# A change to a kernel

A Trainium2 kernel in Tile. Each change is traced through the code before it is run; then its result is given, and at the end why.

## The inputs

From the reference program:

~~~python
kernel_name = 'mk_seq_preln_d4_jaxref_r8_2dfd1f'
~~~

The reference program's inputs, by name, type and shape:

~~~text
L0_attn_x: float32 [4, 1024, 128]
L0_attn_Wq: float32 [128, 128]
L0_attn_Wk: float32 [128, 128]
L0_attn_Wv: float32 [128, 128]
L0_attn_Wb: float32 [128, 8]
L0_attn_ln_w: float32 [128]
L0_attn_ln_b: float32 [128]
L0_ffn_W1: float32 [128, 512]
L0_ffn_b1: float32 [512]
L0_ffn_quantum_phases: float32 [512]
L0_ffn_quantum_weights_real: float32 [512]
L0_ffn_quantum_weights_imag: float32 [512]
L0_ffn_W2: float32 [512, 128]
L0_ffn_b2: float32 [128]
L1_attn_W_Q: float32 [128, 128]
L1_attn_W_KV: float32 [128, 256]
L1_attn_W1: float32 [128, 128]
L1_attn_b1: float32 [128]
L1_attn_W2: float32 [128, 128]
L1_attn_b2: float32 [128]
L1_ffn_gate_w: float32 [128, 8]
L1_ffn_gate_b: float32 [8]
L1_ffn_expert_w: float32 [8, 128, 128]
L1_ffn_expert_b: float32 [8, 128]
L2_attn_Wq: float32 [128, 128]
L2_attn_bq: float32 [128]
L2_attn_Wk: float32 [128, 128]
L2_attn_bk: float32 [128]
L2_attn_Wv: float32 [128, 1024]
L2_attn_bv: float32 [1024]
L2_attn_gamma: float32 [128]
L2_attn_beta: float32 [128]
L2_ffn_W_r: float32 [128, 128]
L2_ffn_W_k: float32 [128, 128]
L2_ffn_W_v: float32 [128, 128]
L2_ffn_mu_r: float32 [128]
L2_ffn_mu_k: float32 [128]
L3_attn_q_w: float32 [128, 128]
L3_attn_k_w: float32 [128, 128]
L3_attn_v_w: float32 [128, 128]
L3_attn_out_w: float32 [128, 128]
L3_attn_out_b: float32 [128]
L3_ffn_w_gate: float32 [8, 128]
L3_ffn_w1: float32 [8, 128, 64]
L3_ffn_w2: float32 [8, 64, 128]
L3_ffn_w3: float32 [8, 128, 64]
L3_ffn_sw1: float32 [128, 128]
L3_ffn_sw2: float32 [128, 128]
L3_ffn_sw3: float32 [128, 128]
L3_ffn_expert_bias: float32 [8]
~~~

## The kernel

This version passes the check below. Parts that the changes do not touch are left out, as marked.

~~~python
import math
from contextlib import ExitStack
import concourse.bass as bass
import concourse.tile as tile
from concourse import mybir
from concourse._compat import with_exitstack
from concourse.masks import make_identity
F32 = mybir.dt.float32
AF = mybir.ActivationFunctionType
ALU = mybir.AluOpType
AX = mybir.AxisListType
PSUM = bass.MemoryType.PSUM
P = 128
NB, SEQ, D = 4, 1024, 128
TPB = SEQ // P
NT = NB * TPB
# ... lines 17 to 20 left out
class Net:
    def __init__(self, ctx, tc, w, out):
# ... lines 23 to 25 left out
        self.const = ctx.enter_context(tc.tile_pool(name="const", bufs=1))
        self.x = self.const.tile([P, NT, D], F32, tag="x", name="x")
        self.xnT = self.const.tile([P, NB * SEQ], F32, tag="xnT", name="xnT")
        self.ident = self.const.tile([P, P], F32, tag="ident", name="ident")
        make_identity(nc, self.ident)
        self.ones = self.const.tile([P, P], F32, tag="ones", name="ones")
        nc.vector.memset(self.ones, 1.0)
        self.eps = self.const.tile([P, 1], F32, tag="eps", name="eps")
        nc.vector.memset(self.eps, EPS)
        self.st0 = self.const.tile([P, NB, TPB, 6], F32, tag="st0", name="st0")
        self.sums = self.const.tile([P, 2, NB, TPB], F32, tag="sums", name="sums")
# ... lines 37 to 41 left out
    def load(self, tag, src, shape):
        t = self.const.tile(shape, F32, tag=tag, name=tag)
        self.nc.sync.dma_start(t, src)
        return t
# ... lines 46 to 57 left out
    def tok(self, t, n=P):
        return self.xnT[:, t * P : t * P + n]
# ... lines 60 to 72 left out
    def layernorm(self, twice=None):
        tc = self.tc
        with tc.tile_pool(name="ln", bufs=2) as pool, tc.tile_pool(name="ln_ps", bufs=4, space=PSUM) as ps:
# ... lines 76 to 79 left out
    def ln_batch(self, pool, ps, b, twice=None):
# ... lines 81 to 141 left out
    def ln_scale(self, pool, ps, b, by, twice=None):
# ... lines 143 to 145 left out
        for n in range(TPB // 4):
            tp = ps.tile([P, 4, P], F32, tag="tp", name="tp")
# ... lines 148 to 155 left out
    def add_bias(self, t, bias):
        xs = self.x[:, t : t + 4, :]
        self.nc.gpsimd.tensor_add(xs, xs, bias.unsqueeze(1).to_broadcast([P, 4, D]))
    def add_four(self, t, ps):
        xs = self.x[:, t : t + 4, :]
# ... lines 161 to 170 left out
    def l0_attn(self):
        nc, tc = self.nc, self.tc
        wkvb, wq, ln_w, ln_b = self.l0
        H, HD, C = 8, 16, 32
        NS, LAG = SEQ // C, 15
        PARTS = (1, 4, 8, 12, 16, 20, 24, 28, 31)
        mm = nc.tensor.matmul
        tok = self.xnT.rearrange("p (c r) -> p c r", r=P)
        with ExitStack() as c_:
# ... lines 180 to 196 left out
            vk = one.tile([P, NS, H, 2 * HD], F32, tag="vk", name="vk")
            beta = one.tile([P, NS, H], F32, tag="beta", name="beta")
            rn = one.tile([P, NS, H], F32, tag="rn", name="rn")
# ... lines 200 to 205 left out
            nc.vector.tensor_copy(pick, self.ident.rearrange("p (j v) -> p j v", j=4)[:, :, 0:HD])
            for S in Ss:
                nc.vector.tensor_scalar_mul(
                    S.rearrange("p g b (j v) -> p (g b) j v", j=4),
                    self.ident.rearrange("p (j v) -> p j v", j=4)[:, :, HD:].unsqueeze(1).to_broadcast([P, 2 * NB, 4, HD]),
# ... lines 211 to 224 left out
            above = one.tile([P, C, C], F32, tag="above", name="above")
# ... lines 226 to 232 left out
            def spread(a):
                return a.unsqueeze(2).to_broadcast([P, H, HD])
            with tc.tile_pool(name="dnl", bufs=NB) as ln, tc.tile_pool(name="dnp", bufs=3, space=PSUM) as pp_, tc.tile_pool(
                name="dnx", bufs=2, space=PSUM
            ) as ps:
                st = [self.stats(ln, self.x[:, b * TPB : (b + 1) * TPB, :], TPB) for b in range(NB)]
                for i in range(TPB):
                    c4 = slice(4 * i, 4 * i + 4)
                    tp = ps.tile([P, NB, P], F32, tag="tp", name="tp")
                    for b in range(NB):
                        xn = ln.tile([P, D], F32, tag="xn", name="xn")
                        self.norm(ln, xn, self.x[:, b * TPB + i, :], *st[b], i)
                        nc.tensor.transpose(tp[:, b, :], xn, self.ident)
                    nc.scalar.copy(
                        tok[:, c4].rearrange("p c (b t) -> p b c t", b=NB), tp.rearrange("p b (c t) -> p b c t", c=4)
                    )
                    for c in (4 * i, 4 * i + 2):
                        c2 = slice(c, c + 2)
                        pp = pp_.tile([P, 2, 512], F32, tag="pp", name="pp")
                        for j in range(2):
                            mm(pp[:, j, 0:264], lhsT=tok[:, c + j], rhs=wkvb, start=True, stop=True)
                        sg = two.tile([P, 2, 136], F32, tag="sg", name="sg")
                        nc.scalar.activation(sg, pp[:, :, 128:264], AF.Sigmoid)
                        v = two.tile([P, 256], F32, tag="pr", name="v", bufs=4).rearrange("p (c d) -> p c d", c=2)
                        nc.vector.tensor_mul(v, pp[:, :, 128:256], sg[:, :, 0:128])
                        nc.scalar.copy(vk[:, c2, :, 0:HD], pp[:, :, 0:128].rearrange("p c (h d) -> p c h d", h=H))
                        nc.vector.tensor_copy(beta[:, c2, :], sg[:, :, 128:136])
                        sh = [P, 2, H, HD]
                        nc.gpsimd.tensor_mul(
                            vk[:, c2, :, HD:], v.rearrange("p c (h d) -> p c h d", h=H),
                            sg[:, :, 128:136].unsqueeze(3).to_broadcast(sh),
                        )
                        sq = two.tile([P, 256], F32, tag="pr", name="sq", bufs=4).rearrange("p (c h d) -> p c h d", c=2, h=H)
# ... lines 266 to 273 stand in the diff
            psm = c_.enter_context(tc.tile_pool(name="dnm", bufs=2, space=PSUM))
            c_.enter_context(tc.manual_schedule())
            sp = psp.tile([P, 2, NB, 64], F32, tag="sp", name="sp")
            z = ups[0].rearrange("p a b -> p (a b)")
# ... lines 278 to 286 stand in the diff
                for g in range(2):
                    for j in range(4):
                        hr = slice(32 * j, 32 * j + 32)
                        mm(sc[:, j, g * P : g * P + P], lhsT=w[hr, g, :], rhs=r[hr, g, :], start=True, stop=True)
                return sc.rearrange("p j (g t) -> p j g t", g=2)
            def flip(c):
                kn = kns[c % len(kns)]
                nc.gpsimd.tensor_mul(kn[:, :, 0:HD], vk[:, c, :, 0:HD], spread(rn[:, c, :]))
                nc.gpsimd.tensor_mul(vk[:, c, :, 0:HD], kn[:, :, 0:HD], spread(beta[:, c, :]))
                tp = ptp.tile([P, 2, 2, P], F32, tag="tp", name="tp")
                for i, t in enumerate((kn, vk[:, c])):
                    for g in range(2):
                        nc.tensor.transpose(
                            tp[:, i, g, :], t[:, 4 * g : 4 * g + 4, :].rearrange("p a b -> p (a b)"), self.ident
                        )
                yield
                kt = two.tile([P, 2, P], F32, tag="kt", name="kt", bufs=LAG + 1)
                nc.scalar.copy(kt, tp[:, 0])
                bt = two.tile([P, 2, P], F32, tag="bt", name="bt", bufs=3)
                nc.scalar.copy(bt, tp[:, 1])
                kT[c] = (kt, bt)
            def gram(c):
                kt, bt = kT[c]
                sc = score(kt, bt, 0)
                yield
                kk = two.tile([P, H, P], F32, tag="kk", name="kk")
                nc.scalar.copy(kk.rearrange("p (j g) t -> p j g t", g=2), sc)
                for b in range(NB):
                    r = slice(C * b, C * b + C)
# ... lines 316 to 319 left out
            def solve(n, part):
# ... lines 321 to 324 left out
                for j in range(PARTS[part], PARTS[part + 1]):
                    yield
                    sh = [P, j, C - 1 - j]
                    pr = two.tile([P, 256], F32, tag="pr", name="pr", bufs=4)
                    pv = pr[:, 0 : sh[1] * sh[2]].rearrange("p (a b) -> p a b", a=sh[1])
                    nc.vector.tensor_mul(
                        pv, T[:, 0:j, j : j + 1].to_broadcast(sh), L[:, j : j + 1, j + 1 :].to_broadcast(sh)
                    )
                    yield
# ... lines 334 to 338 left out
            def by_turns(runs):
                while runs:
                    runs = [r for r in runs if next(r, self) is not self]
                    yield
            def fetch(c):
                tb = tbs[c % len(tbs)]
                for b in range(NB):
                    r = slice(C * b, C * b + C)
                    nc.sync.dma_start(tb[r, :, r], td[c, b].rearrange("h s t -> s h t"))
            def query(n, g):
                if g == 0:
                    qs[n] = two.tile([P, 4, 2, P], F32, tag="qp", name="qp")
                pq = ptp.tile([P, 2, 2, P], F32, tag="tp", name="pq").rearrange("p a b c -> p (a b c)")
                mm(
                    pq, lhsT=wqp[:, 4 * g : 4 * g + 4, :].rearrange("p a b -> p (a b)"),
                    rhs=tok[:, 4 * n : 4 * n + 4], start=True, stop=True,
                )
                nc.scalar.copy(qs[n][:, :, g, :], pq.rearrange("p (c t) -> p c t", c=4))
# ... lines 357 to 380 left out
            def of(n):
                return self.x.rearrange("p (b t) d -> p t b d", b=NB)[:, n]
            def reload(n):
                o = two.tile([P, NB, D], F32, tag="on", name="on", bufs=3)
# ... lines 385 to 398 left out
            def norm(n):
                o, mv, rs = outs.pop(n)
                nc.vector.reciprocal(rs, rs)
                for b in range(NB):
                    nc.vector.scalar_tensor_tensor(o[:, b, :], o[:, b, :], mv[:, b, 0:1], ln_w, ALU.subtract, ALU.mult)
                    xs = of(n)[:, b, :]
# ... lines 405 to 413 left out
            for slot in range(-LAG - 1, NS + 4):
                c = slot
                n, part = divmod(slot + 10, 4)
                cut = by_turns([solve(n - i, part + 4 * i) for i in (1, 0) if 0 <= n - i < NS // 4])
                run = 0 <= c < NS
                ahead = []
                if 0 <= c + 2 < NS:
                    fetch(c + 2)
                for _ in cut:
# ... lines 423 to 428 left out
                if 0 <= c + LAG + 1 < NS:
                    ahead.append(flip(c + LAG + 1))
                if 0 <= c + LAG < NS:
                    ahead.append(gram(c + LAG))
                for step in ahead:
                    next(step)
# ... lines 435 to 438 left out
                for step in ahead[0:1]:
                    next(step, None)
# ... lines 441 to 443 left out
                for step in ahead[1:]:
                    next(step, None)
                if slot - 2 in reloads:
                    root(reloads.index(slot - 2))
                if run:
# ... lines 449 to 454 left out
                    if c + 1 < NS:
                        for j in range(4):
                            r, d = slice(32 * j, 32 * j + HD), slice(HD * j, HD * j + HD)
                            nc.scalar.copy(Ss[(c + 1) % 2][r, :, :, d], sp[r, :, :, d])
                new = apply(c + 1) if 0 <= c + 1 < NS else None
                if run:
# ... lines 461 to 468 left out
                    nc.scalar.copy(ot, oT)
                if new is not None:
                    wus[c + 1] = wu = two.tile([P, 2, P], F32, tag="wu", name="wu")
                    nc.scalar.copy(wu, new)
                if 0 <= c + 2 < NS:
# ... lines 474 to 477 left out
                if run:
# ... lines 479 to 482 left out
                        mm(
                            op[:, g, :], lhsT=ot[:, g, :], rhs=pick.rearrange("p j v -> p (j v)"),
                            start=False, stop=True, skip_group_check=True,
                        )
# ... lines 487 to 492 stand in the diff
                    moments(reloads.index(slot - 1))
                if slot - 2 in reloads:
                    norm(reloads.index(slot - 2))
                if slot - 3 in reloads:
                    next_moments(reloads.index(slot - 3))
    def l0_ffn_load(self):
        W2 = self.w["L0_ffn_W2"]
        self.f0 = dict(
            W1=self.mat("L0_ffn_W1"),
            W2=self.load("L0_ffn_W2", W2.rearrange("(c p) d -> p c d", p=P), [P, 4, D]),
# ... lines 503 to 506 left out
    def turns(self, pool, r, shape):
        nc = self.nc
        n = pool.tile(shape, F32, tag="rnd", name="rnd")
        nc.vector.tensor_scalar(n, r, MAGIC, MAGIC, ALU.add, ALU.subtract)
        nc.vector.tensor_sub(r, r, n)
    def l0_ffn(self, behind):
# ... lines 513 to 516 left out
        with ExitStack() as c_:
# ... lines 518 to 522 left out
            ph = c_.enter_context(tc.tile_pool(name="f0h", bufs=3, space=PSUM))
# ... lines 524 to 528 left out
            def angles():
                nc.vector.tensor_scalar_mul(ang[:, 1, :], f["th"], INV)
                nc.vector.tensor_scalar(ang[:, 2, :], f["th"], INV, 0.25, ALU.mult, ALU.add)
                nc.vector.scalar_tensor_tensor(ang[:, 0, :], f["b1"], 0.1, f["th"], ALU.mult, ALU.add)
# ... lines 533 to 539 left out
            def chunk(n):
                act = two.tile([P, NF, 512], F32, tag="act", name="act")
                for c in range(NF):
                    hp = ph.tile([P, 512], F32, tag="hp", name="hp")
                    nc.tensor.matmul(
                        hp, lhsT=f["W1"][:, c * P : (c + 1) * P], rhs=self.tok(4 * n, 512), start=True, stop=True
# ... lines 546 to 551 left out
                    nc.vector.scalar_tensor_tensor(s, s, co[:, c : c + 1], hp, ALU.mult, ALU.add)
# ... lines 553 to 563 left out
            self.ln_combine(few, self.st0, self.sums[:, 0], self.sums[:, 1])
# ... lines 565 to 593 left out
    def l1_attn(self):
# ... lines 595 to 627 left out
        with tc.tile_pool(name="l1o", bufs=2) as two, tc.tile_pool(name="l1q", bufs=2, space=PSUM) as ps:
            tp = ps.tile([P, D], F32, tag="one", name="tp", bufs=1)
# ... lines 630 to 632 left out
            wp = ps.tile([P, D], F32, tag="one", name="wp", bufs=1)
# ... lines 634 to 636 left out
            b2p = ps.tile([1, D], F32, tag="two", name="b2p", bufs=1)
# ... lines 638 to 640 left out
            bp = ps.tile([P, D], F32, tag="two", name="bp", bufs=1)
# ... lines 642 to 665 left out
    def l1_rounds(self, keep, kT, vT, mask):
# ... lines 667 to 672 left out
        NC = SEQ // CH
        mm = nc.tensor.matmul
        bad = keep.tile([1, 1], mybir.dt.int32, tag="bad", name="bad")
        with ExitStack() as c_:
            one = c_.enter_context(tc.tile_pool(name="rdc", bufs=1))
            two = c_.enter_context(tc.tile_pool(name="rd", bufs=2))
            php = c_.enter_context(tc.tile_pool(name="rdh", bufs=2, space=PSUM))
            pyp = c_.enter_context(tc.tile_pool(name="rdy", bufs=1, space=PSUM))
            ptr = c_.enter_context(tc.tile_pool(name="rdt", bufs=2, space=PSUM))
# ... lines 682 to 694 left out
            class Chunk:
                ident = self.ident
# ... lines 697 to 702 left out
                    self.all = two.tile([P, ITERS + 2, 2, P], F32, tag="all", name="all", bufs=3)
# ... lines 704 to 709 left out
                def k_rows(self):
                    tp = sq(php, "hp")
# ... lines 712 to 868 left out
            tp = ptr.tile([1, NC * 6], F32, tag="tr", name="cp")
# ... lines 870 to 884 left out
    def l1_steps(self, kT, vT):
# ... lines 886 to 889 left out
        with tc.tile_pool(name="stc", bufs=1) as one, tc.tile_pool(name="st", bufs=2) as two, tc.tile_pool(
# ... lines 891 to 902 left out
    def l1_step(self, ps, sb, k, v):
# ... lines 904 to 909 left out
        def step(w, u):
# ... lines 911 to 924 left out
        rp = ps.tile([NB, 4, P], F32, tag="rp", name="rp")
# ... lines 926 to 954 left out
        nc, E = self.nc, 8
# ... lines 956 to 965 left out
        nc.vector.tensor_reduce(r, g, axis=AX.X, op=ALU.max)
        nc.vector.tensor_sub(g, g, rb)
        nc.scalar.activation(g, g, AF.Exp)
        nc.vector.tensor_reduce(r, g, axis=AX.X, op=ALU.add)
# ... lines 970 to 972 left out
    def l1_ffn(self):
        nc, tc = self.nc, self.tc
        gw, gb, ew = self.f1
        E, OWN = 8, 5
        with ExitStack() as c:
# ... lines 978 to 985 left out
            ps = c.enter_context(tc.tile_pool(name="f1p", bufs=2, space=PSUM))
# ... lines 987 to 1011 left out
            def tile_of(t, g):
                xs = self.x[:, t, :]
                eps = []
                for h in range(2):
                    ep = ps.tile([P, 4, D], F32, tag="ep", name="ep", bufs=3)
                    nc.tensor.matmul(
                        ep.rearrange("p a b -> p (a b)"), lhsT=self.tok(t),
                        rhs=ew[:, 4 * h : 4 * h + 4, :].rearrange("p a b -> p (a b)"), start=True, stop=True,
                    )
                    eps.append(ep)
                sc = two.tile([P, E - OWN, D], F32, tag="sc", name="sc")
                for e in range(OWN, E):
                    nc.scalar.mul(sc[:, e - OWN, :], eps[e // 4][:, e % 4, :], g[:, e : e + 1])
                for e in range(OWN):
                    nc.vector.scalar_tensor_tensor(xs, eps[e // 4][:, e % 4, :], g[:, e : e + 1], xs, ALU.mult, ALU.add)
                for e in range(OWN, E):
                    nc.gpsimd.tensor_add(xs, xs, sc[:, e - OWN, :])
# ... lines 1029 to 1045 left out
    def attentions(self):
# ... lines 1047 to 1049 left out
        TURNS = 2 * TPB
        LAG = 11
# ... lines 1052 to 1060 left out
        with ExitStack() as c:
# ... lines 1062 to 1067 left out
            nc.vector.tensor_reduce(wvs, a2["wv"].rearrange("p (d j) -> p d j", j=8), axis=AX.X, op=ALU.add)
            row = one.tile([1, P], F32, tag="row", name="row")
            nc.vector.tensor_reduce(row, a2["bv"].rearrange("p (d j) -> p d j", j=8), axis=AX.X, op=ALU.add)
            vp = sm.tile([P, P], F32, tag="sm", name="vp")
            nc.tensor.matmul(vp, lhsT=self.ones[0:1, :], rhs=row, start=True, stop=True)
# ... lines 1073 to 1077 left out
            M = NB * (two_.G + three.G)
            ends = M * TURNS + LAG + 1
            md = dram.tile([M, 2, 4, 4, P], F32, tag="md", name="md")
            ones = one.tile([1, 4, 32], F32, tag="ones1", name="ones1")
            nc.gpsimd.memset(ones, 0.0)
            nc.gpsimd.memset(ones[:, :, ONE : ONE + 1], 1.0)
            cp = sm.tile([P, 1], F32, tag="sm", name="cp")
            nc.tensor.matmul(
                cp, lhsT=ones.rearrange("p a b -> p (a b)"), rhs=self.ones[0:1, 0:1], start=True, stop=True
            )
            col = one.tile([P, 1], F32, tag="onec", name="onec")
            nc.vector.tensor_copy(col, cp)
            w1 = self.f0["W1"]
# ... lines 1091 to 1096 stand in the diff
            nc.vector.tensor_scalar_mul(wh, wvf, 0.5)
            kring = [one.tile([P, SEQ], F32, tag=f"k{i}", name=f"k{i}") for i in range(3)]
            qring = [one.tile([P, SEQ], F32, tag=f"q{i}", name=f"q{i}") for i in range(3)]
            zero = one.tile([8, 256], F32, tag="zero", name="zero")
            vring = [one.tile([P, TPB * 16, 32], F32, tag=f"v{i}", name=f"v{i}") for i in range(2)]
# ... lines 1102 to 1104 left out
            def ready(i):
                nc.gpsimd.memset(qring[i], 0.0)
                nc.scalar.copy(kring[i], col.to_broadcast([P, SEQ]))
# ... lines 1108 to 1116 left out
            state = [dict(q=qring[m % 3], k=kring[m % 3]) for m in range(M)]
            batch = [dict() for _ in range(2 * NB)]
            for m, st in enumerate(state):
# ... lines 1120 to 1125 left out
            def pair(name):
                return [pap.tile([P, 512], F32, tag="pa", name=name) for _ in range(2)]
# ... lines 1128 to 1134 left out
            def turned(name, src):
                ps = pair(name)
                for i in range(TPB):
                    nc.tensor.transpose(ps[i // 4][:, i % 4 * P : i % 4 * P + P], src(i), self.ident)
                return ps
            def value(n):
                ba = batch[n]
                L, b = ba["L"], ba["b"]
                pv = products("pv", lambda i: self.tok(b * TPB + i), L.wv)
# ... lines 1144 to 1146 left out
                nc.scalar.copy(v[0], pv[0])
# ... lines 1148 to 1150 left out
                row = vrow.rearrange("p (h d) -> p h d", h=L.H).unsqueeze(1).to_broadcast([P, 4, L.H, L.HD])
                v4, p4 = ([t.rearrange("p (i h) d -> p i h d", h=L.H) for t in ts] for ts in (v, pv))
                nc.gpsimd.tensor_add(v4[0], v4[0], row)
                if n < 2:
                    nc.scalar.copy(v[1], pv[1])
# ... lines 1156 to 1158 left out
            def project(n, name):
# ... lines 1160 to 1164 left out
                for i in range(2):
                    nc.tensor.matmul(pp[i], lhsT=w_, rhs=self.tok(b * TPB + 4 * i, 512), start=True, stop=True)
                lo, hi = halves(t)
                if col_ is None:
                    nc.scalar.copy(lo, pp[0])
# ... lines 1170 to 1308 left out
            def at(turn, rnd, what, *args):
                jobs.setdefault((turn, rnd), []).append((what, args))
# ... lines 1311 to 1319 left out
            def heads(n):
                ba = batch[n]
                b, H, HD = ba["b"], 8, 16
                xs = self.x[:, b * TPB : (b + 1) * TPB, :]
                o, sums = ba["o"], ba["s"][0:H]
                rec = two.tile([P, TPB, 16], F32, tag="rec", name="rec")[:, :, 0:H]
                def weights():
                    tp = [t.rearrange("p (r h) -> p r h", r=4) for t in pair("tp")]
# ... lines 1328 to 1332 left out
                def turn():
                    ov = o.rearrange("p (s r) -> p r s", r=8)
                    tp = turned("tp2", lambda r: ov[:, r, :])
# ... lines 1336 to 1344 left out
            def mixed_heads(n):
                ba = batch[n]
                b, H, HD = ba["b"], 16, 8
                o, sums, corr = ba["o"], ba["s"], ba["corr"]
                xs = self.x[:, b * TPB : (b + 1) * TPB, :]
# ... lines 1350 to 1353 left out
                def weights():
                    tp = [t.rearrange("p (i h) -> p i h", i=4) for t in pair("tp")]
# ... lines 1356 to 1361 left out
                def turn():
                    tp = turned("tp2", lambda i: o[:, i * P : i * P + P])
# ... lines 1364 to 1368 left out
                def back():
                    tp = [t.rearrange("p (i d) -> p i d", i=4) for t in turned("tp3", lambda i: att[:, i, :])]
# ... lines 1371 to 1415 left out
            def flip(b, key):
                tp = turned("lt", lambda i: key["xn"][:, i, :])
# ... lines 1418 to 1440 left out
            def receptance(key):
                rp = products("rp", lambda i: key["mr"][:, i * P : i * P + P], wr)
# ... lines 1443 to 1460 left out
            def mix_in(b, key, half):
                xs = self.x[:, b * TPB + 4 * half : b * TPB + 4 * half + 4, :]
# ... lines 1463 to 1502 left out
            for m in range(M):
                t = m * TURNS
# ... lines 1505 to 1510 left out
                if m + 1 < M:
                    for name in ("k", "q"):
                        at(t + (9 if m else 3), 1, spread, m + 1, name)
                at(t + LAG + TURNS + 1, 1, collect, m)
            for i in range(2):
                at((three.first - 2 + 2 * i) * TURNS + LAG + 5, 1, sums_last, i)
# ... lines 1517 to 1520 left out
            for i, (what, args) in enumerate(((project, (1, "k")), (project, (1, "q")), (value, (1,)))):
                at(6 + i, 1, what, *args)
            for i, (what, args) in enumerate(((ready_v, (0,)), (ready_m, ()), (ready, (1,)), (ready, (2,)), (ready_v, (1,)))):
                at(i, 1, what, *args)
            def logits(b):
                pg = bank("pg")[:, 0 : TPB * 8]
                for i in range(TPB):
                    nc.tensor.matmul(
                        pg[:, 8 * i : 8 * i + 8], lhsT=self.tok(b * TPB + i), rhs=self.f3["gate"], start=True, stop=True
# ... lines 1530 to 1545 left out
            ranking = self.route(scratch, 0, 3 * TPB)
            def advance(steps):
                for _ in range(steps):
                    next(ranking, None)
            for b in range(NB - 1):
# ... lines 1551 to 1554 left out
                at(u + 4, 1, variance, key)
                at(u + 5, 1, newton, key)
                at(u + 6, 1, rows, b, key, range(4))
                at(u + 7, 1, rows, b, key, range(4, 8))
                at(u + 11, 1, flip, b, key)
# ... lines 1560 to 1565 stand in the diff
                    flows[n] = self.shared(
                        n, lambda: pap.tile([P, 512], F32, tag="pa", name="sh"),
                        lambda: two.tile([P, 4, 512], F32, tag="es", name="es", bufs=3)[:, 0, :],
                    )
                next(flows[n], None)
            for i, (n, step) in enumerate(
# ... lines 1572 to 1580 stand in the diff
            t = 0
            while t < ends or jobs:
                w = t - LAG
                scans, weighs = t < M * TURNS, 0 <= w < M * TURNS
                do(t, 0)
                if scans and not weighs:
                    scan_alone(t // TURNS, t % TURNS)
                elif weighs:
                    for half in range(2):
                        js = (2 * half, 2 * half + 1)
                        if scans:
                            exps = weigh(w // TURNS, w % TURNS, js, [bank(), bank()])
                            score, reduce = scan(t // TURNS, t % TURNS, 1 - half)
# ... lines 1594 to 1597 left out
                        elif half == 0:
                            banks = [bank(), bank()] + pair("pe")
                            weigh(w // TURNS, w % TURNS, range(4), banks)()
                if 1 <= w <= M * TURNS:
                    gather((w - 1) // TURNS, (w - 1) % TURNS, not scans)
# ... lines 1603 to 1617 left out
            wq=self.mat("L3_attn_q_wT"), wk=self.mat("L3_attn_k_wT"), wv=self.mat("L3_attn_v_wT"),
            wo=self.mat("L3_attn_out_wT"), bo=self.spread("L3_attn_out_b"),
        )
    def l3_ffn_load(self):
        nc = self.nc
# ... lines 1623 to 1631 stand in the diff
    def route(self, alloc, t0, n):
        nc, v, E = self.nc, self.nc.vector, 8
        own = slice(t0, t0 + n)
        g = self.score[:, own, :]
        r = alloc("gr", [P, n])
        rb = r.unsqueeze(2).to_broadcast([P, n, E])
# ... lines 1638 to 1642 left out
        v.tensor_reduce(r, g, axis=AX.X, op=ALU.max)
        v.tensor_sub(g, g, rb)
        nc.scalar.activation(g, g, AF.Exp)
        yield
        v.tensor_reduce(r, g, axis=AX.X, op=ALU.add)
        yield
        v.reciprocal(r, r)
        yield
        v.tensor_mul(g, g, rb)
        yield
        v.tensor_add(s, g, self.f3["bias"].unsqueeze(1).to_broadcast([P, n, E]))
        yield
        two = s.rearrange("p t (g two) -> p t g two", two=2)
        v.tensor_add(gs, two[:, :, :, 0], two[:, :, :, 1])
        yield
        def against(c, s, n_):
            for i in range(n_):
                for q, op in ((slice(0, i), ALU.is_ge), (slice(i + 1, n_), ALU.is_gt)):
                    if q.stop > q.start:
                        sh = [P, n, q.stop - q.start]
                        v.tensor_tensor(c[:, :, i, q], s[:, :, q], s[:, :, i : i + 1].to_broadcast(sh), op)
                        yield
        yield from against(c4, gs, 4)
        v.tensor_reduce(keep, c4, axis=AX.X, op=ALU.add)
        yield
        v.tensor_scalar(keep, keep, 2.0, None, ALU.is_lt)
        yield
        v.tensor_scalar(off, keep, 1.0, BIG, ALU.subtract, ALU.mult)
        yield
        sh = [P, n, 4, 2]
        v.tensor_mul(two, two, keep.unsqueeze(3).to_broadcast(sh))
        yield
        v.tensor_add(two, two, off.unsqueeze(3).to_broadcast(sh))
        yield
        yield from against(c8, s, E)
        v.tensor_reduce(rank, c8, axis=AX.X, op=ALU.add)
        yield
        for j in range(2):
            v.tensor_scalar(self.hot[:, own, j, :], rank, float(j), None, ALU.is_equal)
            yield
        for j in range(2):
            v.tensor_mul(tmp, self.hot[:, own, j, :], g)
            yield
            v.tensor_reduce(self.wt[:, own, j], tmp, axis=AX.X, op=ALU.add)
            yield
    def shared(self, n, bank, room):
        nc, f = self.nc, self.f3
        gp, up = bank(), bank()
        nc.tensor.matmul(gp, lhsT=f["s1"], rhs=self.tok(4 * n, 512), start=True, stop=True)
        nc.tensor.matmul(up, lhsT=f["s3"], rhs=self.tok(4 * n, 512), start=True, stop=True)
        yield
        s = room()
        nc.scalar.activation(s, gp, AF.Tanh, scale=0.5)
        nc.vector.scalar_tensor_tensor(s, s, 1.0, gp, ALU.add, ALU.mult)
        nc.vector.tensor_mul(s, up, s)
        yield
        op = bank()
        for i in range(4):
            nc.tensor.matmul(op[:, i * P : i * P + P], lhsT=s[:, i * P : (i + 1) * P], rhs=self.s2h, start=True, stop=True)
        yield
        xs = self.x[:, 4 * n : 4 * n + 4, :]
        nc.vector.tensor_add(xs, op.rearrange("p (i d) -> p i d", i=4), xs)
    def l3_ffn(self):
        nc, tc, f = self.nc, self.tc, self.f3
        E, HID, Q = 8, 64, NT * 2 // 4
        hot, wt = self.hot, self.wt
        with ExitStack() as c:
            one = c.enter_context(tc.tile_pool(name="f3c", bufs=1))
# ... lines 1711 to 1731 stand in the diff
            past = one.tile([P, NT * 2, E + 1], F32, tag="past", name="past")
# ... lines 1733 to 1794 stand in the diff
            def onehot(eng, q):
                eng.tensor_mul(
                    z[:, q : q + 8], span[:, q : q + 8].unsqueeze(3).to_broadcast(sh),
                    hot.rearrange("p t j e -> p (t j) e")[:, q : q + 8].unsqueeze(2).to_broadcast(sh),
# ... lines 1799 to 1852 stand in the diff
                nc.tensor.matmul(
                    po, lhsT=hT[:, g * E : (g + 1) * E], rhs=f["w2"][:, g, :], start=g == 0, stop=g == E - 1
                )
            nc.vector.tensor_add(self.x[0:E, 0, :], po, self.x[0:E, 0, :])
    def run(self):
# ... lines 1858 to 1861 left out
        self.const = self.ctx.enter_context(tc.tile_pool(name="const2", bufs=1))
# ... lines 1863 to 1870 left out
        for sl in (slice(TPB, 2 * TPB), slice(2 * TPB, 3 * TPB), slice(3 * TPB, 4 * TPB), slice(1, TPB), slice(0, 1)):
# ... lines 1872 to 1901 left out
~~~

## The check

Each version is built for the chip and then run in the instruction-level simulator with its race detector on. The run must end, and the outputs must be finite and agree with the reference within bounds. A version can fail by a data race, a semaphore race, a deadlock, NaN or inf, wrong values, a read of memory that it has not written, or a refusal by the build. The simulator fills memory that was never written with NaN and refuses most reads of bytes that still belong to an earlier tile. Tile gives a tile its slot at its first write; tiles of one tag take their slots in the order in which the code first writes them, while other ready work may be reordered; a deadlock over slots is found when the kernel is built.

## Change 1, to the kernel above

~~~diff
--- before.py
+++ after.py
@@ -266,8 +266,9 @@
                         nc.gpsimd.tensor_mul(sq, vk[:, c2, :, 0:HD], vk[:, c2, :, 0:HD])
                         nc.vector.tensor_reduce(rn[:, c2, :], sq, axis=AX.X, op=ALU.add)
                 nc.scalar.activation(rn, rn, AF.Sqrt)
-                nc.vector.tensor_scalar_max(rn, rn, 1e-12)
-                nc.vector.reciprocal(rn, rn)
+                for cs in (slice(0, 4), slice(4, NS)):
+                    nc.vector.tensor_scalar_max(rn[:, cs, :], rn[:, cs, :], 1e-12)
+                    nc.vector.reciprocal(rn[:, cs, :], rn[:, cs, :])
             psc = c_.enter_context(tc.tile_pool(name="dns", bufs=1, space=PSUM))
             ptp = c_.enter_context(tc.tile_pool(name="dnt", bufs=1, space=PSUM))
             psp = c_.enter_context(tc.tile_pool(name="dnu", bufs=1, space=PSUM))
@@ -278,9 +279,6 @@
             for g in range(2):
                 mm(sp[:, g].rearrange("p a b -> p (a b)"), lhsT=z[:, 0:P], rhs=z, start=g == 0, stop=True, skip_group_check=True)
             kT, qs, Ls, Ts, late = {}, {}, {}, {}, {}
-            for t in range(0, NT, 4):
-                xs = self.x[:, t : t + 4, :]
-                nc.vector.tensor_add(xs, xs, ln_b.unsqueeze(1).to_broadcast([P, 4, D]))
             wide = psc.tile([P, 4, 512], F32, tag="sc", name="wide")
             def score(w, r, use):
                 sc = wide[:, :, 2 * P * use : 2 * P * use + 2 * P]
@@ -487,6 +485,8 @@
                     o = two.tile([P, D], F32, tag="o", name="o")
                     nc.scalar.copy(o, op.rearrange("p g d -> p (g d)"))
                     nc.sync.dma_start(od[:, c * C : (c + 1) * C, :], o)
+                if 0 <= slot < TPB:
+                    nc.gpsimd.tensor_add(of(slot), of(slot), ln_b.unsqueeze(1).to_broadcast([P, NB, D]))
                 if slot in reloads:
                     reload(reloads.index(slot))
                 if slot - 1 in reloads:
@@ -1091,6 +1091,7 @@
             self.score = w1[:, 0 : NT * 8].rearrange("p (t e) -> p t e", e=8)
             self.wt = w1[:, NT * 8 : NT * 10].rearrange("p (t j) -> p t j", j=2)
             self.s2h = w1[:, NT * 10 : NT * 10 + D]
+            self.early = w1[:, NT * 10 + D : NT * 10 + D + 8]
             self.hot = self.f0["W2"].rearrange("p c (a j e) -> p (c a) j e", j=2, e=8)
             nc.vector.tensor_scalar_mul(self.s2h, self.f3["s2"], 0.5)
             wh = one.tile([P, D], F32, tag="wh", name="wh")
@@ -1560,6 +1561,11 @@
                 at(u + 12, 1, logits, b)
             for i in range(12):
                 at(M * TURNS + i, 1, advance, 4)
+            def early_counts():
+                nc.vector.tensor_reduce(
+                    self.early, self.hot[:, 0 : 3 * TPB].rearrange("p t j e -> p e (t j)"), axis=AX.X, op=ALU.add
+                )
+            at(M * TURNS + 11, 1, early_counts)
             flows = {}
             def shared(n, step):
                 if n not in flows:
@@ -1572,9 +1578,8 @@
                 ((0, 0), (1, 0), (0, 1), (0, 2), (1, 1), (2, 0), (0, 3), (1, 2), (2, 1), (1, 3))
             ):
                 at(ends, 1, shared, n, step)
-            for i, (n, step) in ((1, (2, 2)), (3, (3, 0)), (5, (3, 1)), (5, (2, 3)), (7, (3, 2))):
+            for i, (n, step) in ((1, (2, 2)), (3, (2, 3))):
                 at(ends + 3 + i, 1, shared, n, step)
-            self.flow3 = flows
             def do(t, rnd):
                 for what, args in jobs.pop((t, rnd), ()):
                     what(*args)
@@ -1623,9 +1628,12 @@
         w13 = self.const.tile([D, 8, 2, 64], F32, tag="w13", name="w13")
         nc.sync.dma_start(w13[:, :, 0, :], self.w["L3_ffn_w1"].rearrange("e d h -> d e h"))
         nc.sync.dma_start(w13[:, :, 1, :], self.w["L3_ffn_w3"].rearrange("e d h -> d e h"))
+        w2 = self.const.tile([P, 8, D], F32, tag="w2d", name="w2d")
+        for i in range(2):
+            nc.sync.dma_start(w2[64 * i : 64 * i + 64], self.w["L3_ffn_w2"].rearrange("e h d -> h e d"))
         self.f3 = dict(
             gate=self.mat("L3_ffn_w_gateT"), w13=w13,
-            w2=self.load("L3_ffn_w2", self.w["L3_ffn_w2"].rearrange("e h d -> h e d"), [64, 8, D]),
+            w2=w2,
             s1=self.mat("L3_ffn_sw1T"), s2=self.mat("L3_ffn_sw2T"), s3=self.mat("L3_ffn_sw3T"),
             bias=self.spread("L3_ffn_expert_bias"),
         )
@@ -1711,21 +1719,43 @@
             two = c.enter_context(tc.tile_pool(name="f3", bufs=2))
             ps = c.enter_context(tc.tile_pool(name="f3p", bufs=2, space=PSUM))
             c.enter_context(tc.manual_schedule())
-            flows = self.flow3
-            def shared(n, step):
-                if n not in flows:
-                    flows[n] = self.shared(
-                        n, lambda: ps.tile([P, 512], F32, tag="sh", name="sh", bufs=3),
-                        lambda: two.tile([P, 512], F32, tag="s", name="s"),
-                    )
-                next(flows[n], None)
+            def shared(n):
+                gu = ps.tile([P, 2, 512], F32, tag="rp", name="gu")
+                for i, w in enumerate(("s1", "s3")):
+                    nc.tensor.matmul(gu[:, i, :], lhsT=f[w], rhs=self.tok(4 * n, 512), start=True, stop=True)
+                yield
+                s = two.tile([P, 512], F32, tag="s", name="s")
+                v = two.tile([P, 512], F32, tag="v", name="v")
+                nc.scalar.activation(s, gu[:, 0, :], AF.Silu)
+                nc.scalar.copy(v, gu[:, 1, :])
+                nc.gpsimd.tensor_mul(s, s, v)
+                yield
+                op = ps.tile([P, 4, P], F32, tag="sh", name="op")
+                for i in range(4):
+                    nc.tensor.matmul(op[:, i, :], lhsT=s[:, i * P : (i + 1) * P], rhs=f["s2"], start=True, stop=True)
+                yield
+                nc.scalar.copy(v, op.rearrange("p i d -> p (i d)"))
+                xs = self.x[:, 4 * n : 4 * n + 4, :]
+                nc.gpsimd.tensor_add(xs, xs, v.rearrange("p (i d) -> p i d", i=4))
+                yield
             def go(gen, steps):
                 for _ in range(steps):
                     next(gen, None)
+            def hold():
+                gu = ps.tile([P, 4, P], F32, tag="sh", name="hold")
+                nc.tensor.matmul(
+                    gu.rearrange("p i d -> p (i d)"), lhsT=self.ones, rhs=self.tok(0, 512), start=True, stop=True
+                )
             def space(tag, shape):
                 return one.tile(shape, F32, tag="rk" + tag, name="rk" + tag)
+            tiny = one.tile([P, 1], F32, tag="tiny", name="tiny")
+            nc.scalar.activation(tiny, self.eps, AF.Sqrt)
             z = one.tile([P, NT * 2, E, E], F32, tag="z", name="z")
             rows = one.tile([P, NT, 2], F32, tag="ri", name="rows")
+            xp = one.tile([P, E, 2, E, E], F32, tag="xp", name="xp")
+            nc.gpsimd.memset(xp, 0.0)
+            for g in range(E):
+                nc.gpsimd.tensor_copy(xp[:, g, :, g, :], self.xnT[:, 0:E].unsqueeze(1).to_broadcast([P, 2, E]))
             nc.gpsimd.iota(
                 rows, pattern=[[2 * P, NT], [1, 2]], base=0, channel_multiplier=2, allow_small_or_imprecise_dtypes=True
             )
@@ -1733,62 +1763,70 @@
             nc.gpsimd.memset(past[:, :, 0:1], 1.0)
             sums = one.tile([P, 4, 4 + E], F32, tag="part", name="sums")
             nc.gpsimd.memset(sums, 0.0)
-            xp = one.tile([P, 15 * E], F32, tag="xp", name="xp")
-            nc.gpsimd.memset(xp, 0.0)
-            nc.gpsimd.tensor_copy(xp[:, 7 * E : 8 * E], self.xnT[:, 0:E])
             b = NB - 1
             self.ln_sums(two, b)
             by = self.ln_moments(two, b)
-            shared(3, 3)
-            pu = ps.tile([E * E, P], F32, tag="pd", name="pu", bufs=1)
+            pu = ps.tile([P, P], F32, tag="pd", name="pu", bufs=1)
             for g in range(E):
                 nc.tensor.matmul(
-                    pu, lhsT=xp[:, (7 - g) * E : (15 - g) * E], rhs=f["w13"][:, g, :, :].rearrange("p a b -> p (a b)"),
+                    pu, lhsT=xp[:, g].rearrange("p k a b -> p (k a b)"), rhs=f["w13"][:, g, :, :].rearrange("p a b -> p (a b)"),
                     start=g == 0, stop=g == E - 1,
                 )
-            u = one.tile([E * E, P], F32, tag="u", name="u")
+            parts = {n: shared(n) for n in range(3, 8)}
+            go(parts[3], 1)
+            u = one.tile([P, P], F32, tag="u", name="u")
             nc.vector.tensor_copy(u, pu)
-            shared(4, 0)
+            hold()
             xn = one.tile([P, TPB, D], F32, tag="xn", name="xn")
             self.ln_rows(xn, b, by)
             for n in range(2):
-                tp = ps.tile([P, 4, P], F32, tag="zp", name="tp")
+                tp = ps.tile([P, 4, P], F32, tag="sh", name="tp")
                 for i in range(4):
                     nc.tensor.transpose(tp[:, i, :], xn[:, 4 * n + i, :], self.ident)
                 if n:
                     nc.vector.tensor_copy(self.tok(b * TPB + 4 * n, 512), tp.rearrange("p a b -> p (a b)"))
                 else:
                     nc.scalar.copy(self.tok(b * TPB + 4 * n, 512), tp.rearrange("p a b -> p (a b)"))
-            shared(4, 1)
+            nc.scalar.activation(tiny, self.eps, AF.Exp)
             pg = ps.tile([P, TPB, E], F32, tag="pd", name="pg", bufs=1)
             for i in range(TPB):
                 nc.tensor.matmul(pg[:, i, :], lhsT=self.tok(b * TPB + i), rhs=f["gate"], start=True, stop=True)
             nc.vector.tensor_copy(self.score[:, b * TPB :, :], pg)
             ranking = self.route(space, b * TPB, TPB)
             go(ranking, 1)
-            shared(4, 2)
-            shared(5, 0)
-            shared(4, 3)
-            shared(5, 1)
-            go(ranking, 14)
-            shared(5, 2)
-            shared(6, 0)
-            shared(5, 3)
-            shared(6, 1)
+            go(parts[4], 1)
+            go(parts[3], 1)
+            go(parts[4], 1)
+            go(parts[3], 1)
+            go(parts[5], 1)
+            go(parts[4], 1)
+            go(parts[5], 1)
+            go(parts[3], 1)
+            go(parts[6], 1)
+            go(parts[5], 1)
+            go(parts[6], 1)
+            go(parts[4], 1)
+            go(parts[7], 1)
+            go(parts[6], 1)
+            go(parts[7], 1)
+            go(parts[5], 1)
+            hold()
             go(ranking, 100)
-            shared(6, 2)
-            shared(7, 0)
-            nc.vector.tensor_reduce(sums[:, 0, 4:], hot.rearrange("p t j e -> p e (t j)"), axis=AX.X, op=ALU.add)
+            nc.vector.tensor_reduce(
+                sums[:, 0, 4:], hot[:, b * TPB :].rearrange("p t j e -> p e (t j)"), axis=AX.X, op=ALU.add
+            )
+            nc.vector.tensor_add(sums[:, 0, 4:], sums[:, 0, 4:], self.early)
             for i in range(3):
                 nc.vector.tensor_add(sums[:, i + 1, 4:], sums[:, i, 4:], sums[:, i, 4 - (1 << i) : 4 - (1 << i) + E])
             ends = ps.tile([P, E], F32, tag="pd", name="ends", bufs=1)
             nc.tensor.matmul(ends, lhsT=self.ones, rhs=sums[:, 3, 4:], start=True, stop=True)
-            shared(7, 1)
+            go(parts[7], 1)
+            for _ in range(2):
+                hold()
             nc.vector.tensor_tensor(
                 past[:, :, 1:], rows.rearrange("p t j -> p (t j)").unsqueeze(2).to_broadcast([P, NT * 2, E]),
                 ends.unsqueeze(1).to_broadcast([P, NT * 2, E]), ALU.is_ge,
             )
-            shared(7, 2)
             span = one.tile([P, NT * 2, E], F32, tag="span", name="span")
             nc.vector.tensor_sub(span, past[:, :, 0:E], past[:, :, 1:])
             sh = [P, 8, E, E]
@@ -1799,54 +1837,58 @@
                 )
             wf = wt.rearrange("p t j -> p (t j)")
             zTs, sgs = {}, {}
+            flips = ps.tile([P, 2, 2, P], F32, tag="zp", name="zp", bufs=1)
             def turn(q):
-                zp = ps.tile([E * E, 4, P], F32, tag="zp", name="zp")
-                for i in range(4):
-                    nc.tensor.transpose(
-                        zp[:, i, :], z[:, 4 * q + i, :, :].rearrange("p a b -> p (a b)"), self.ident
-                    )
-                zTs[q] = zT = two.tile([E * E, 4, P], F32, tag="zT", name="zT")
+                zp = flips[:, q % 2]
+                for m in range(2):
+                    n = 4 * q + 2 * m
+                    nc.tensor.transpose(zp[:, m, :], z[:, n : n + 2, :, :].rearrange("p n a b -> p (n a b)"), self.ident)
+                zTs[q] = zT = two.tile([P, 2, P], F32, tag="zT", name="zT")
                 nc.scalar.copy(zT, zp)
             def pick(q):
-                rp = ps.tile([P, 4, 2, HID], F32, tag="rp", name="rp")
+                rp = ps.tile([P, 2, 512], F32, tag="rp", name="rp")
+                rp = rp[:, :, 0 : 4 * HID].rearrange("p k (m a) -> p k m a", m=2)
                 zT = zTs.pop(q)
-                for i in range(4):
-                    nc.tensor.matmul(
-                        rp[:, i, :, :].rearrange("p a b -> p (a b)"), lhsT=zT[:, i, :], rhs=u, start=True, stop=True
-                    )
-                ri = two.tile([P, 4, 2 * HID], F32, tag="rr", name="ri_")
+                for m in range(2):
+                    for k in range(2):
+                        r = slice(HID * k, HID * k + HID)
+                        nc.tensor.matmul(rp[:, k, m, :], lhsT=zT[r, m, :], rhs=u[r, :], start=True, stop=True)
+                ri = two.tile([P, 2, 2, 2 * HID], F32, tag="rr", name="ri_")
                 nc.vector.tensor_mul(
-                    ri, rp.rearrange("p i a b -> p i (a b)"),
-                    wf[:, 4 * q : 4 * q + 4].unsqueeze(2).to_broadcast([P, 4, 2 * HID]),
+                    ri, rp,
+                    wf[:, 4 * q : 4 * q + 4].rearrange("p (m k) -> p k m", k=2).unsqueeze(3).to_broadcast([P, 2, 2, 2 * HID]),
                 )
-                sgs[q] = sg = two.tile([P, 4, HID], F32, tag="sg", name="sg", bufs=3)
-                nc.scalar.activation(sg, ri[:, :, 0:HID], AF.Silu)
-                nc.gpsimd.tensor_mul(sg, sg, ri[:, :, HID:])
+                sgs[q] = sg = two.tile([P, 2, 2, HID], F32, tag="sg", name="sg", bufs=4)
+                nc.scalar.activation(sg, ri[:, :, :, 0:HID], AF.Silu)
+                nc.gpsimd.tensor_mul(sg, sg, ri[:, :, :, HID:])
             onehot(nc.vector, 0)
-            onehot(nc.gpsimd, 8)
-            ph = ps.tile([HID, E * E], F32, tag="pd", name="ph", bufs=1)
+            onehot(nc.gpsimd, 16)
+            onehot(nc.vector, 8)
+            onehot(nc.gpsimd, 24)
+            ph = ps.tile([P, E * E], F32, tag="pd", name="ph", bufs=1)
             def gathered(q):
                 sg = sgs.pop(q)
-                for i in range(4):
-                    n = 4 * q + i
-                    nc.tensor.matmul(
-                        ph, lhsT=sg[:, i, :], rhs=z[:, n, :, :].rearrange("p a b -> p (a b)"),
-                        start=n == 0, stop=n == NT * 2 - 1,
-                    )
-            for k in range(Q + 3):
+                for m in range(2):
+                    for k in range(2):
+                        n = 4 * q + 2 * m + k
+                        nc.tensor.matmul(
+                            ph[HID * k : HID * k + HID, :], lhsT=sg[:, k, m, :],
+                            rhs=z[:, n, :, :].rearrange("p a b -> p (a b)"), start=n < 2, stop=n >= NT * 2 - 2,
+                        )
+            for k in range(Q + 4):
                 if k < Q:
                     turn(k)
-                    if k % 2 == 0 and k < Q - 4:
-                        onehot(nc.gpsimd, 4 * k + 16)
                 if 1 <= k <= Q:
                     pick(k - 1)
-                if k == 1:
-                    shared(7, 3)
-                if k >= 3:
-                    gathered(k - 3)
-                if k == 0:
-                    shared(6, 3)
-            hT = one.tile([HID, E * E], F32, tag="hT", name="hT")
+                if k in (2, 4, 6, 8):
+                    onehot(nc.vector, 4 * k + 24)
+                if k in (2, 4):
+                    go(parts[4 + k // 2], 1)
+                if k == 6:
+                    go(parts[7], 1)
+                if k >= 4:
+                    gathered(k - 4)
+            hT = one.tile([P, E * E], F32, tag="hT", name="hT")
             nc.vector.tensor_copy(hT, ph)
             po = ps.tile([E, D], F32, tag="pd", name="po", bufs=1)
             for g in range(E):
~~~

### Trace

1. Hunks in order.
- H1: max and reciprocal on `rn` split into chunks 0:4 and 4:32.
- H2: the VectorE loop adding `ln_b` to `x` is removed.
- H3: a GpSimd add of `ln_b` to `of(slot)` for slots 0..7.
- H4: `self.early` is a view of `W1` columns `NT*10+D` onward, 8 wide.
- H5: `early_counts` reduces `hot[:, 0:24]` into `early` at turn `M*TURNS+11`.
- H6: shared group 3 leaves the attention schedule; `flow3` is dropped.
- H7: `w2` becomes [128, 8, D], loaded twice.
- H8: new `shared` (PSUM tags `rp` [P,2,512], `sh`; SBUF `s`, `v`), `hold`, `tiny`, 5-D `xp`.
- H9: `pu`, `u` become [P,P]; `tp` moves to `sh`; new `go` order; counts in two parts.
- H10: `flips` (tag `zp`, bufs=1), paired `turn`, row-tiled `pick`, column-tiled `gathered`, new `onehot` schedule, `hT` [P,64].

2. H1. The slices cover NS = 32 chunks once each, with the same operations. Closed.

3. H2/H3. `of(n)` is tile n of each batch; slots 0..7 times 4 batches give all 32 tiles once. Addition into `xs` in `norm` commutes with it. Does a statistic of `x` see a tile before `ln_b`? `next_moments` runs at `slot - 3 in reloads`. Group n needs chunks 4n..4n+3 stored, so its reload falls at slot 4n+3 or later, after slot n. The `reloads` list itself is left out. No PSUM operand reaches GpSimd here.

4. H4/H5. `early` spans columns 448..456 of a W1 that is 512 wide (four blocks of P); `s2h` ends at 448. Is `hot[:, 0:24]` complete when `early_counts` reads it? Yields in `route`: five up to the bias add, one for `gs`; `against(4)` gives 6, since i=0 and i=3 each lose one slice; reduce, `keep`, `off`, mul, add give 5; `against(8)` gives 14; `rank` 1; `hot` 2. Total 6+6+5+14+1+2 = 34 steps to write both `hot` halves. Twelve `advance(4)` calls give 48, and the job list appends `early_counts` after the last advance at the same key. The read follows the write; all 40 steps finish too.

5. H6. In attention: group 0 has steps 0..3, group 1 steps 0..3, group 2 steps 0,1 then 2,3. Four `next` calls finish the old generator. Group 3 now runs wholly in `l3_ffn`, so no token group is added twice or missed: 0..2 there, 3..7 here.

6. PSUM banks in `f3p`: `rp` 4 KiB × 2 = 4 banks, `sh` 2 KiB × 2 = 2, `pd` 1, `zp` 2·2·128·4 = 2 KiB = 1. Total 8, exactly full. `ln_sums` and `ln_moments` receive only `two`. SBUF growth: `xp` 4096 − 480 bytes, `v` 4 KiB, one more `sg` 1 KiB; `zT` halves. `w2` keeps 4 KiB per partition. The total cannot be formed.

7. Steps per part. Part 3: four calls. Part 4: four. Part 5: four. Part 6: three, then k=4 (`4+2`) gives the fourth; k=2 calls part 5 a fifth time, which ends harmlessly through `next(gen, None)`. Part 7: two, one after `ends`, the fourth at k=6. All finish. Parts 6 and 7 read `tok` of batch 3, written by the copies before them. `xp` reads `xnT[:, 0:8]`, batch 0, written in attention. Silu(g)·u times `s2` equals (tanh(g/2)+1)·g·u times `s2h`. In `shared`, GpSimd touches only `s`, `v`, `x`.

8. Slot order, tag `rp` (2): gu3 is freed at step 2 of part 3, before gu5 is written; gu4 before gu6; gu5 before gu7. Clear.

9. Tag `sh` (2): hold, tp0, tp1, op3, op4 (both live), then op3 is copied out; op5 is allocated in `go(parts[5])` before part 4's last step. At that point op3 is free and op4 live, so op5 takes op3's slot. Then op4 is copied out, op6 written, op5 copied out, hold, op7. Op6 stays live until k=4 and op7 until k=6.

10. After op7 come two `hold()` calls, each allocating tag `sh`. Both slots belong to op6 and op7. The first hold matmul needs op6 released, which needs `nc.scalar.copy(v, op...)` of part 6, coded at k=4. Under `tc.manual_schedule()` the code's order is taken per engine; the Trainium skill page "TensorE: Matmul & The Clock Gate" says matmuls start in program order, and ScalarE's queue is strict FIFO. On ScalarE, the copy of op6 stands behind `nc.scalar.copy(zT, zp)` of `turn(0)`, which needs transposes queued on TensorE behind the hold. That is a cycle: hold → copy op6 → copy zT0 → transpose → hold.

11. Test of the count in step 7. Calls on part 6 in the list: "go(parts[6], 1)" appears after part 3's last, after part 5's third, after part 7's first: three calls, so op6 is written and not read. `4 + k // 2` at k=2 is 5, at k=4 is 6. Part 5's calls: after part 3's third, after part 4's third, after part 6's first, and last before `hold()`: four. The count stands. Part 7: two in the list, the third after `ends` writes op7. Both `sh` slots are held at the two holds.

12. A similar point lies earlier, on `v` and `s` (2 slots). `v` of part n lives to step 4. v3 and v4 are written, then part 5's step 2 writes v5 before part 3's step 4. On ScalarE, `nc.scalar.copy(v5, gu)` needs v3's slot, released only after `nc.scalar.copy(v3, op3)`, coded later on the same engine. In FIFO order that is a cycle on one queue. If ready work were reordered, the v3 copy could pass ahead, its op3 being ready; likewise the op6 copy could pass in step 10, since it needs only op6 and v6. The verdict thus turns on whether `manual_schedule` pins the order while a slot is awaited. The passing code under it freed each `s` and `sh` slot before reuse.

13. Rest. `xp` duplicates columns so `pu` rows 64k+8g+b repeat; `pick` row tiles k write banks k apart. `gathered` starts at n=0,1 on different quadrant pairs, which the Trainium skill page "PSUM — Partial Sum Buffer" calls independent; doubled `w2` sums both halves. `flips` halves share a bank that Tile serializes. `onehot` 32 at k=2 precedes turn 8; 56 at k=8 precedes turn 14.

14. Weighing. Values, PSUM space and coverage close. The v5 write of step 12 and the holds of step 10 each wait on a slot freed only by later instructions; in written order both deadlock at build, v5 first. A pass needs reordering inside the manual schedule. Deadlock is forecast.

Verdict before the run: it deadlocks (chance of passing: 40 in 100).

### Result

The version deadlocked.

~~~text
DeadlockException: Deadlock detected!
Tile v_27323 (needed by I-27325, InstTensorCopy from kernel.py::1730) is waiting for a slot of tag 'v' (without tag= or offset=, a tile's tag is its name) of pool 'f3' (bufs=2); all of that tag's slots are held by v_27300, v_27305.
If the tiles on a line above must be live at the same time, raise bufs= for their tag or give some of them another tag.
  line 1940, in kernel: with tile.TileContext(nc) as tc:
~~~

## Trying a fix

Step 12 found it. In the message `v_27300` and `v_27305` are the tiles of parts 3 and 4, and `v_27323` is that of part 5. `v` must end within its step; a fresh tile there costs no space. Step 10's holds need a tag other than `sh`: `zp` is idle.

~~~diff
--- before.py
+++ after.py
@@ -1735,4 +1735,5 @@
                     nc.tensor.matmul(op[:, i, :], lhsT=s[:, i * P : (i + 1) * P], rhs=f["s2"], start=True, stop=True)
                 yield
+                v = two.tile([P, 512], F32, tag="v", name="ov")
                 nc.scalar.copy(v, op.rearrange("p i d -> p (i d)"))
                 xs = self.x[:, 4 * n : 4 * n + 4, :]
@@ -1743,5 +1744,5 @@
                     next(gen, None)
             def hold():
-                gu = ps.tile([P, 4, P], F32, tag="sh", name="hold")
+                gu = ps.tile([P, 4, P], F32, tag="zp", name="hold", bufs=1)
                 nc.tensor.matmul(
                     gu.rearrange("p i d -> p (i d)"), lhsT=self.ones, rhs=self.tok(0, 512), start=True, stop=True
~~~

Each `v` tile is now written and last read inside one step, so two slots suffice. Every hold comes before the first write of `flips`, in a 2 KiB bank already counted, and `sh` serves only `tp` and `op`, at most two live. Neither pool grows. What remains are faults the deadlock hid: an SBUF total that cannot be formed, the two accumulation groups of `ph` in one bank, and left-out users of `W1`. Chance of passing: 77 in 100.

The patched version passed the check.

The run confirms that both mends together build and pass; the patched version was not run on a chip. The patch cures the fault and gives up no part of the change. Two sentences before the run say too much: `v` need not end within its step, since in written order at most three of its tiles are live and a third slot would also serve; and the three points listed as faults the deadlock hid were only risks, none of which appeared in the run. The `v` mend was never run alone, so no run proves the other half, moving `hold()` off `sh`, necessary. At k=2 the loop still calls `go(parts[5], 1)` on a part whose four steps are done; that call is harmless, and could be cut, but the same line at k=4 gives part 6 its fourth step and must stay for it.

## Why change 1 failed

The rule starts with a count: where, in written order, the tiles of one tag between first write and last access outnumber its slots, a first write waits for a slot. It deadlocks if every access that would free one stands behind that write on its engine or depends on work that does. Here the waiting write is a ScalarE copy, and under `tc.manual_schedule()` it holds back the later ScalarE copy out of `op`, on which the GpSimd add that would free a slot depends. The message bears this out.

Before the change `l3_ffn` had no `v`, and `s` was last read in step 3, ahead of the next part's first write of `s`.

On a chip. The build stops while the instructions are being ordered, so no program exists and nothing reaches a chip.

The trace in hindsight. The forecast was right. Step 12 decided it. The result settles its doubt: the later copy out of `op` did not pass the waiting write. Step 12 is wrong to name `s` beside `v`: the matmuls of part 3's third step read its `s` for the last time before part 5 writes its own, so two slots suffice for `s`.

Step 4's sum of 34 holds, but "all 40 steps" is false: the printed lines of `route` give 34+4 = 38 yields, still within the 48 advances. Step 6 holds: `zT` goes from 2 KiB to 1 KiB per partition, and `xp` from 480 to 4096 bytes.

Step 3 rested on the left-out `reloads`. Step 10's cycle was not run alone: the build stopped first at `v`, and the patched version removes both.

To carry over. When generator steps are interleaved under a manual schedule, list for each pool tag the first write and last access of every tile in written order, and count the live tiles. Where the count exceeds `bufs`, check that an access that frees a slot neither stands behind the waiting write on its engine nor depends on work that does; in straight code, a count that stays within `bufs` is enough for that tag. A tile reused in a late step, or a filler matmul that allocates a shared tag, raises that count.
